# Extra TensorE matmuls after the slot-inversion step of the routing phase, to keep the PE clock up

A Trainium2 kernel in raw Bass, reviewed for correctness before it was run.

## The reference

~~~python
import numpy as np
import jax
import jax.numpy as jnp
def _softmax(x, axis=-1):
    return jax.nn.softmax(x, axis=axis)
def _gelu(x):
    return jax.nn.gelu(x, approximate=True)
def _silu(x):
    return jax.nn.silu(x)
def _sigmoid(x):
    return jax.nn.sigmoid(x)
def _layernorm(x, axis=-1, eps=1e-05):
    m = jnp.mean(x, axis=axis, keepdims=True)
    v = jnp.var(x, axis=axis, keepdims=True)
    return (x - m) / jnp.sqrt(v + eps)
def _scatter_add(tgt, idx, src, axis=0):
    return tgt.at[idx].add(src)
def _segment_sum(src, seg, n):
    return jax.ops.segment_sum(src, seg, n)
kernel_name = 'mk_sandwich_d1_jaxref_r8_d90a60'
def setup_inputs(seed: int=0):
    np.random.seed(seed)
    _w = jnp.asarray
    def _L0_attn_setup():
        import jax, jax.numpy as jnp
        import numpy as np
        B, S, D = (2, 256, 128)
        H, P = (16, 64)
        NUM_OUT = 128
        key = jax.random.key(seed)
        ks = jax.random.split(key, 9)
        sc = 0.05
        return {'x': jax.random.normal(ks[0], (B, S, D), jnp.float32), 'q_w': jax.random.normal(ks[1], (H, P, D), jnp.float32) * sc, 'q_b': jax.random.normal(ks[2], (H, 1, P), jnp.float32) * sc, 'k_w': jax.random.normal(ks[3], (H, P, D), jnp.float32) * sc, 'k_b': jax.random.normal(ks[4], (H, 1, P), jnp.float32) * sc, 'v_w': jax.random.normal(ks[5], (H, P, D), jnp.float32) * sc, 'v_b': jax.random.normal(ks[6], (H, 1, P), jnp.float32) * sc, 'l_w': jax.random.normal(ks[7], (NUM_OUT, P * H), jnp.float32) * sc, 'l_b': jax.random.normal(ks[8], (1, NUM_OUT), jnp.float32) * sc}
    _L0_attn_in = _L0_attn_setup()
    def _L0_ffn_setup():
        import jax, jax.numpy as jnp
        import numpy as np
        B, S, D, FF, E, L = (8, 256, 128, 512, 16, 4)
        def _unipool_layer(xt, router, W1, W2):
            logits = xt @ router
            probs = jax.nn.softmax(logits, axis=-1)
            w = jnp.max(probs, axis=-1)
            idx = jnp.argmax(probs, axis=-1)
            def body(acc, params):
                w1, w2, i = params
                h = jax.nn.silu(xt @ w1) @ w2
                sel = jnp.where(idx == i, w, 0.0)
                return (acc + sel[:, None] * h, None)
            out, _ = jax.lax.scan(body, jnp.zeros_like(xt), (W1, W2, jnp.arange(W1.shape[0])))
            return out
        key = jax.random.key(seed)
        k0, k1, k2, k3 = jax.random.split(key, 4)
        x = jax.random.normal(k0, (B, S, D), dtype=jnp.float32)
        routers = jax.random.normal(k1, (L, D, E), dtype=jnp.float32) * 0.02
        W1 = jax.random.normal(k2, (E, D, FF), dtype=jnp.float32) * 0.02
        W2 = jax.random.normal(k3, (E, FF, D), dtype=jnp.float32) * 0.02
        return {'x': x, 'routers': routers, 'W1': W1, 'W2': W2}
    _L0_ffn_in = _L0_ffn_setup()
    _d = {'L0_attn_x': _L0_attn_in['x'], 'L0_attn_q_w': _L0_attn_in['q_w'], 'L0_attn_q_b': _L0_attn_in['q_b'], 'L0_attn_k_w': _L0_attn_in['k_w'], 'L0_attn_k_b': _L0_attn_in['k_b'], 'L0_attn_v_w': _L0_attn_in['v_w'], 'L0_attn_v_b': _L0_attn_in['v_b'], 'L0_attn_l_w': _L0_attn_in['l_w'], 'L0_attn_l_b': _L0_attn_in['l_b'], 'L0_ffn_routers': _L0_ffn_in['routers'], 'L0_ffn_W1': _L0_ffn_in['W1'], 'L0_ffn_W2': _L0_ffn_in['W2']}
    _x0 = _d['L0_attn_x']
    _d['L0_attn_x'] = jax.random.normal(jax.random.fold_in(jax.random.key(seed), 1), (4, 512, 128), dtype=_x0.dtype)
    del _x0
    return _d
def reference(L0_attn_x, L0_attn_q_w, L0_attn_q_b, L0_attn_k_w, L0_attn_k_b, L0_attn_v_w, L0_attn_v_b, L0_attn_l_w, L0_attn_l_b, L0_ffn_routers, L0_ffn_W1, L0_ffn_W2):
    def _L0_attn_ref(x, q_w, q_b, k_w, k_b, v_w, v_b, l_w, l_b):
        import jax, jax.numpy as jnp
        import numpy as np
        B, S, D = (2, 256, 128)
        H, P = (16, 64)
        NUM_OUT = 128
        q = jnp.einsum('bsd,hpd->bhsp', x, q_w) + q_b
        k = jnp.einsum('bsd,hpd->bhsp', x, k_w) + k_b
        v = jnp.einsum('bsd,hpd->bhsp', x, v_w) + v_b
        scores = jnp.einsum('bhqp,bhkp->bhqk', q, k) / jnp.sqrt(jnp.float32(P))
        attn = jax.nn.softmax(scores, axis=2)
        ctx = jnp.einsum('bhqk,bhkp->bqhp', attn, v)
        concat = ctx.reshape(ctx.shape[0], ctx.shape[1], H * P)
        out = concat @ l_w.T + l_b
        return out
    def _L0_ffn_ref(x, routers, W1, W2):
        import jax, jax.numpy as jnp
        import numpy as np
        B, S, D, FF, E, L = (8, 256, 128, 512, 16, 4)
        def _unipool_layer(xt, router, W1, W2):
            logits = xt @ router
            probs = jax.nn.softmax(logits, axis=-1)
            w = jnp.max(probs, axis=-1)
            idx = jnp.argmax(probs, axis=-1)
            def body(acc, params):
                w1, w2, i = params
                h = jax.nn.silu(xt @ w1) @ w2
                sel = jnp.where(idx == i, w, 0.0)
                return (acc + sel[:, None] * h, None)
            out, _ = jax.lax.scan(body, jnp.zeros_like(xt), (W1, W2, jnp.arange(W1.shape[0])))
            return out
        b, s, d = x.shape
        xt = x.reshape(-1, d)
        def step(carry, router):
            return (_unipool_layer(carry, router, W1, W2), None)
        xt, _ = jax.lax.scan(step, xt, routers)
        return xt.reshape(b, s, d)
    x = L0_attn_x
    x = x + _layernorm(_L0_attn_ref(_layernorm(x, axis=-1), L0_attn_q_w, L0_attn_q_b, L0_attn_k_w, L0_attn_k_b, L0_attn_v_w, L0_attn_v_b, L0_attn_l_w, L0_attn_l_b), axis=-1)
    x = x + _layernorm(_L0_ffn_ref(_layernorm(x, axis=-1), L0_ffn_routers, L0_ffn_W1, L0_ffn_W2), axis=-1)
    return x
_drawn_inputs = setup_inputs
def setup_inputs(seed=0):
    import zlib
    import numpy as np
    out = dict(_drawn_inputs(seed))
    spreads = {}
    factors = {'L0_attn_q_b': 8.0,
     'L0_attn_k_b': 3.369,
     'L0_ffn_routers': 8.0,
     'L0_ffn_W1': 8.0,
     'L0_ffn_W2': 8.0}
    for name, (base, spread) in spreads.items():
        noise = np.random.default_rng([zlib.crc32(name.encode()), seed]).standard_normal(out[name].shape)
        drawn = base * np.exp(spread * noise) if base else spread * noise
        out[name] = jnp.asarray(drawn.astype(out[name].dtype))
    for name, factor in factors.items():
        out[name] = (out[name] * factor).astype(out[name].dtype)
    return out
~~~

## The kernel before

This version passed the check below.

Parts that the change does not touch are left out, as marked.

~~~python
from contextlib import ExitStack
import concourse.bass as bass
from concourse import mybir
F32 = mybir.dt.float32
F16 = mybir.dt.float16
BF16 = mybir.dt.bfloat16
F32R = mybir.dt.float32r
I32 = mybir.dt.int32
ALU = mybir.AluOpType
ACT = mybir.ActivationFunctionType
AX_X = mybir.AxisListType.X
P = 128
LN_EPS = 1e-5
W_SCALE = 64.0
ROUND = 1.5 * 2.0 ** 23
ROW = P + 2
INVALID = 100.0
def sandwich_kernel(nc, x_in, q_w, q_b, k_w, k_b, v_w, v_b, l_w, l_b, routers, W1, W2, out):
    B, S, D = x_in.shape
    H, DH, _ = q_w.shape
    L, _, E = routers.shape
    FF = W1.shape[2]
    NT = B * S // P
    TPB = S // P
    HD = H * DH
    NPAIR = H // 2
    NP = B * NPAIR
    FC = FF // P
    NS = NT + E - 1
    GROUPS = [range(g, min(g + 8, NS)) for g in range(0, NS, 8)]
    NGR = len(GROUPS)
    GROUPS0 = [range(0, NT - TPB), range(NT - TPB, NT)]
    NGR0 = len(GROUPS0)
    HALF = 2048
# ... lines 35 to 37 left out
    rows = nc.dram_tensor("rows", [1 + NS * P, ROW], F32, kind="Internal").ap()
    ffn_out = nc.dram_tensor("ffn_out", [NT * P, ROW], F32, kind="Internal").ap()
    with ExitStack() as ctx:
        def sem(name):
            return ctx.enter_context(nc.semaphore(name))
        def sb(name, shape, dt=F32, of=ctx):
            return of.enter_context(nc.sbuf_tensor(name, shape, dt))
# ... lines 45 to 59 left out
        before = sb("before", [P, P], BF16)
        ones = sb("ones", [P, P], BF16)
        iota_b = sb("iota_b", [P, P], F16)
        iota_a = sb("iota_a", [P, NS])
# ... lines 64 to 94 left out
        w1_hi = sb("w1_hi", [P, E * FF], F32R)
        w1_lo = sb("w1_lo", [P, E * FF], F32R)
        expert_m = sb("expert_m", [P, NS, E])
        xg = sb("xg", [P, NS, ROW])
        on_b = sb("on_b", [P, NS, P], F16)
        on_a = sb("on_a", [P, NS, NS], F16)
        lg = sb("lg", [P, NS, E])
        rel = sb("rel", [P, NS, E])
        cand = sb("cand", [P, NS, E])
        ex = sb("ex", [P, NS, E])
        chosen = sb("chosen", [P, NS, E], BF16)
        part = sb("part", [P, E])
        earlier = sb("earlier", [P, E], BF16)
        ranked = sb("ranked", [P, NS, E])
        first = sb("first", [P, NS, E])
        under = sb("under", [P, NS, E])
        lmax = sb("lmax", [P, NS])
        zsum = sb("zsum", [P, NS])
        weight = sb("weight", [P, NS])
        expert = sb("expert", [P, NS])
        empty = sb("empty", [P, NS])
        rank = sb("rank", [P, NS])
        tile_in = sb("tile_in", [P, NS])
        pos_a = sb("pos_a", [P, NS])
        pos_b = sb("pos_b", [P, NS])
        tiles_e = sb("tiles_e", [P, E])
        cum_e = sb("cum_e", [P, E])
        first_e = sb("first_e", [P, E])
        eid = sb("eid", [P, NS])
        beyond = sb("beyond", [P, NS])
        w_off = sb("w_off", [P, NS], I32)
        src_i = sb("src_i", [P, NS], I32)
        slot_hi = sb("slot_hi", [P, 2, P], F32R)
        slot_lo = sb("slot_lo", [P, 2, P], F32R)
        th = sb("th", [P, 2, FF])
        act_h = sb("act_h", [P, 2, FF])
        yT = sb("yT", [P, 2, P])
        tok_i = sb("tok_i", [P, NS], I32)
        rowsT = hT[:, :, :, :].rearrange("p u c k -> p u (c k)")
        got = w1_raw[:, 0:NT * ROW].rearrange("p (t d) -> p t d", d=ROW)
        ps = [ctx.enter_context(nc.psum_tensor(f"ps{i}", [P, 512], F32)) for i in range(8)]
        ps_ctx, ps_q, ps_k, ps_v = ps[4:8]
        x_loaded = [sem(f"x_loaded{b}") for b in range(B)]
        b_loaded, w_loaded, vb_loaded, ffn_loaded = sem("b_loaded"), sem("w_loaded"), sem("vb_loaded"), sem("ffn_loaded")
        router_loaded = sem("router_loaded")
        consts = sem("consts")
        ln_stat, ln_var, ln_std, ln_rstd, ln_out = sem("ln_stat"), sem("ln_var"), sem("ln_std"), sem("ln_rstd"), sem("ln_out")
        lb_hi = sem("lb_hi")
        ln_out_s = sem("ln_out_s")
        prep_T, prep_hi, prep_done = sem("prep_T"), sem("prep_hi"), sem("prep_done")
        q_ready, k_ready, v_ready = sem("q_ready"), sem("k_ready"), sem("v_ready")
        q_hi, k_hi, q_lo, k_lo = sem("q_hi"), sem("k_hi"), sem("q_lo"), sem("k_lo")
        v_out = sem("v_out")
        q_stacked, k_stacked = ([[sem(f"{m}_stacked{u}{hd}") for hd in range(2)] for u in range(2)]
                                for m in "qk")
        scores_ready, max_done, nmax_done, exp_done = sem("scores_ready"), sem("max_done"), sem("nmax_done"), sem("exp_done")
        rsum_done, vp_done, ctx_step, ctx_copied = sem("rsum_done"), sem("vp_done"), sem("ctx_step"), sem("ctx_copied")
        proj_ready, shift_ready, att_done, x1_done = sem("proj_ready"), sem("shift_ready"), sem("att_done"), sem("x1_done")
        xn_T, xn_copied, rows_written = sem("xn_T"), sem("xn_copied"), sem("rows_written")
        numbered, filled = sem("numbered"), sem("filled")
        logits0_ready, lg_copied, rel_ready, exp_ready = sem("logits0_ready"), sem("lg_copied"), sem("rel_ready"), sem("exp_ready")
        chosen_ready, ranks_ready, ranks_read = sem("chosen_ready"), sem("ranks_ready"), sem("ranks_read")
        weight_ready, on_a_ready, on_b_ready, inv_ready = sem("weight_ready"), sem("on_a_ready"), sem("on_b_ready"), sem("inv_ready")
        src_ready, w_off_ready = sem("src_ready"), sem("w_off_ready")
        route = sem("route")
        gathered = [sem(f"gathered{t}") for t in range(NS)]
        w1_hi_ready, w1_lo_pool, w1_lo_dve, lo_out = sem("w1_hi_ready"), sem("w1_lo_pool"), sem("w1_lo_dve"), sem("lo_out")
        xT_in, xT_out, h_in, th_done, h_done = sem("xT_in"), sem("xT_out"), sem("h_in"), sem("th_done"), sem("h_done")
        hT_in, hT_out, y_in, y_done = sem("hT_in"), sem("hT_out"), sem("y_in"), sem("y_done")
        yT_in, yT_out, logit_in = sem("yT_in"), sem("yT_out"), sem("logit_in")
        y_written = sem("y_written")
        slot_stat, slot_done = sem("slot_stat"), sem("slot_done")
        scattered = sem("scattered")
        got_loaded = [sem(f"got_loaded{b}") for b in range(B)]
        fin_std, fin_rstd, fin_shift = sem("fin_std"), sem("fin_rstd"), sem("fin_shift")
        fin_norm = [sem("fin_norm_v"), sem("fin_norm_s")]
        fin_ready, stored = sem("fin_ready"), sem("stored")
        block = ctx.enter_context(nc.Block())
        ps_xT, ps_yT, ps_y, ps_rank = ps[0:4]
        ps_h, ps_hT, ps_inv = ps[4:6], ps[6:8], ps[0]
        ROUTE0_STEPS, ROUTE_STEPS = 33, 65
        ROUTE_AT = [[tiles[-1] + 5 + n for n in range(8)] for tiles in GROUPS[:-1]]
        last_group = GROUPS[-2][-1] + 5
        ROUTE_AT[-1] = [last_group + n for n in (0, 0, 1, 1, 2, 3, 4, 5)]
        RANKS_AT = [at[3] for at in ROUTE_AT]
        EXP_AT = [at[0] for at in ROUTE_AT] + [NS + 99]
        ps_out = [ps_q, ps_k, ps_v, ps_ctx]
        ps_lg = [ps[1]] * (B - 1) + [ps[0]]
        EARLY_SPLITS, DVE_SPLITS = 4, 5
        NV = 2
        SC = float(DH) ** -0.5 / (W_SCALE * W_SCALE)
        PREP = [("x", b, 0) for b in range(B)] + [("w", m, g) for m in (1, 0, 2, 3) for g in range(2)]
        NPREP = len(PREP) - 2
        NLN = 3
        @block.sync
        def _(sp):
            for b in range(B):
                sp.dma_start(x_sb[:, b * TPB:(b + 1) * TPB, :], x_rows[:, b * TPB:(b + 1) * TPB, :]).then_inc(x_loaded[b], 16)
            def stack_k(u):
                for hd in range(2):
                    for half in range(2):
                        sp.dma_start(k_stack[64 * half:64 * half + 64, u, hd, :, :],
                                     k_pair[64 * hd:64 * hd + 64, u, :, :]).then_inc(k_stacked[u][hd], 16)
            def stack_q(u):
                for half, hd, hl in ((0, 0, 0), (1, 0, 1), (1, 1, 0), (0, 1, 1)):
                    sp.dma_start(q_stack[64 * half:64 * half + 64, u, hd, :],
                                 q_pair[64 * hd:64 * hd + 64, u, hl, :]).then_inc(q_stacked[u][hd], 16)
            def load_expert(e):
                sp.dma_start(w1_raw[:, bass.ds(e * FF, FF)].unsqueeze(1),
                             W1[bass.ds(e, 1), :, :].rearrange("e d f -> d e f")).then_inc(ffn_loaded, 16)
                sp.dma_start(w2_sb[:, bass.ds(e * FC * D, FC * D)].rearrange("p (c d) -> p c d", c=FC),
                             W2[bass.ds(e, 1), :, :].rearrange("e (c p) d -> p (e c) d", p=P)).then_inc(ffn_loaded, 16)
            for i in range(2):
                sp.wait_ge(k_lo, i + 1)
                stack_k(i)
                sp.wait_ge(q_lo, i + 1)
                stack_q(i)
            load_expert(0)
            with sp.Fori(1, NP // 2) as g:
                scored = [sp.to_reg(16 * g - 8), sp.to_reg(16 * g)]
                written = [sp.to_reg(2 * g + 1), sp.to_reg(2 * g + 2)]
                for u in range(2):
                    sp.wait_ge(scores_ready, scored[u])
                    sp.wait_ge(k_lo, written[u])
                    stack_k(u)
                    sp.wait_ge(q_lo, written[u])
                    stack_q(u)
                load_expert(g)
            sp.wait_ge(ctx_step, 4 * NP)
            for b in range(B):
                sp.dma_start(x_sb[:, b * TPB:(b + 1) * TPB, :], x_rows[:, b * TPB:(b + 1) * TPB, :]).then_inc(x_loaded[b], 16)
            sp.wait_ge(ffn_loaded, 32 * E)
            sp.dma_start(rows[0:1, :], w1_raw[0:1, 0:ROW]).then_inc(rows_written, 16)
            sp.dma_start(rows[1 + NT * P:1 + NS * P, :].rearrange("(t p) d -> p t d", p=P),
                         w1_raw[:, 0:(NS - NT) * ROW].rearrange("p (t d) -> p t d", d=ROW)).then_inc(rows_written, 16)
            sp.wait_ge(numbered, 1)
            sp.wait_ge(weight_ready, NGR0)
            for b in range(B):
                sp.dma_start(rows[1 + b * S:1 + (b + 1) * S, :].rearrange("(t p) d -> p t d", p=P),
                             xn[:, b * TPB:(b + 1) * TPB, :]).then_inc(rows_written, 16)
            with sp.Fori(0, L - 1) as l:
                weighted = [sp.to_reg(NGR * l + g + NGR0 + 1) for g in range(NGR)]
                sp.wait_ge(xT_in, sp.to_reg(NS * l + NS))
                for g, tiles in enumerate(GROUPS):
                    sp.wait_ge(weight_ready, weighted[g])
                    lo, hi = tiles[0], tiles[-1] + 1
                    sp.dma_start(rows[1 + lo * P:1 + hi * P, :].rearrange("(t p) d -> p t d", p=P),
                                 xg[:, lo:hi, :]).then_inc(y_written, 16)
            sp.wait_ge(scattered, 16 * NS)
            for b in range(B):
                sp.dma_start(got[:, b * TPB:(b + 1) * TPB, :],
                             ffn_out[b * S:(b + 1) * S, :].rearrange("(t p) d -> p t d", p=P)).then_inc(got_loaded[b], 16)
            for b in range(B):
                sp.wait_ge(fin_ready, b + 1)
                sp.dma_start(out_rows[:, b * TPB:(b + 1) * TPB, :], got[:, b * TPB:(b + 1) * TPB, 0:D]).then_inc(stored, 16)
            sp.wait_ge(stored, 16 * B)
        @block.gpsimd
        def _(pool):
            nc.gpsimd.memset(ident[:, :], 0.0).then_inc(consts, 1)
            nc.gpsimd.memset(eps[:, :], LN_EPS).then_inc(consts, 1)
            pool.wait_ge(consts, 2)
            nc.gpsimd.affine_select(out=ident[:, :], in_=ident[:, :], compare_op=ALU.not_equal, fill=1.0,
                                    base=0, pattern=[[-1, P]], channel_multiplier=1).then_inc(consts, 1)
            nc.gpsimd.memset(minus_sc[:, :], -SC).then_inc(consts, 1)
            g = dict(allow_small_or_imprecise_dtypes=True)
            nc.gpsimd.iota(iota_b[:, :], [[1, P]], base=0, channel_multiplier=0, **g).then_inc(consts, 1)
            nc.gpsimd.iota(iota_a[:, :], [[1, NS]], base=0, channel_multiplier=0, **g).then_inc(consts, 1)
            low_tiles = HALF // P
            nc.gpsimd.iota(label[:, 0:low_tiles], [[P, low_tiles]], base=1, channel_multiplier=1, **g).then_inc(consts, 1)
            nc.gpsimd.iota(label[:, low_tiles:NS], [[P, NS - low_tiles]], base=1 - HALF, channel_multiplier=1, **g).then_inc(consts, 1)
            nc.gpsimd.memset(one_row[:, :], 1.0).then_inc(consts, 1)
            nc.gpsimd.memset(ones[:, :], 1.0).then_inc(consts, 1)
            nc.gpsimd.memset(before[:, :], 1.0).then_inc(consts, 1)
            pool.wait_ge(consts, 11)
            nc.gpsimd.affine_select(out=before[:, :], in_=before[:, :], compare_op=ALU.is_ge, fill=0.0,
                                    base=-1, pattern=[[1, P]], channel_multiplier=-1).then_inc(consts, 1)
            pool.dma_start(router_sb[:, :].rearrange("p (l e) -> p l e", l=L),
                           routers.rearrange("l d e -> d l e")).then_inc(router_loaded, 16)
            with pool.Fori(0, NP) as i:
                for n in range(2 * TPB):
                    pool.wait_ge(max_done, 8 * i + (n + 1))
# ... lines 276 to 278 left out
            nc.gpsimd.iota(xn[:, :, D:ROW], [[P, NT], [0, ROW - D]], base=0, channel_multiplier=1,
                           allow_small_or_imprecise_dtypes=True).then_inc(numbered, 1)
            pool.wait_ge(proj_ready, B)
            nc.gpsimd.iota(expert_m[:, :, :], [[0, NS], [1, E]], base=-E, channel_multiplier=0,
                           allow_small_or_imprecise_dtypes=True).then_inc(filled, 1)
            def gather(t):
                pool.indirect_dma_start(xg[:, t, :], None, rows, bass.IndirectOffsetOnAxis(ap=src_i[:, t:t + 1], axis=0)
# ... lines 286 to 305 left out
            for t in range(NS):
                pool.wait_ge(slot_done, t + 1)
                pool.indirect_dma_start(ffn_out, bass.IndirectOffsetOnAxis(ap=tok_i[:, t:t + 1], axis=0),
                                        xg[:, t, :], None, bounds_check=NT * P - 1, oob_is_err=False
                                        ).then_inc(scattered, 16)
        @block.tensor
        def _(pe):
            pe.wait_ge(consts, 3)
            pe.wait_ge(b_loaded, 48)
            nb = 2 * NPAIR
            nc.tensor.transpose(ps_v[:, 0:nb], brow[:, :], ident[0:nb, 0:nb]).then_inc(prep_T, 1)
            def prepare(n):
                kind, m, g = PREP[n]
# ... lines 319 to 327 left out
                for c in range(4):
                    src_ = w_raw[:, m, 4 * g + c, :] if kind == "w" else xn[:, TPB * m + c, 0:D]
                    last = nc.tensor.transpose(ps[n % 4][:, c * P:(c + 1) * P], src_, ident[:, :])
                last.then_inc(prep_T, 1)
            for n in range(NPREP):
                prepare(n)
            PASSES = [(wT_hi, xT_hi), (wT_lo, xT_hi), (wT_hi, xT_lo)]
            def project_qk(dst, m, tok, pair):
                for n, (w, x) in enumerate(PASSES):
                    last = nc.tensor.matmul(dst[:, :], w[:, m, bass.ds(pair * P, P)], x[:, bass.ds(tok, S)],
                                            start=(n == 0), stop=(n == 2))
                return last
            def project_v(tok, pair):
                for t in range(TPB):
                    for n, (w, x) in enumerate(PASSES):
                        last = nc.tensor.matmul(ps_v[:, t * P:(t + 1) * P], x[:, bass.ds(tok + t * P, P)],
                                                w[:, 2, bass.ds(pair * P, P)], start=(n == 0), stop=(n == 2))
                return last
            def scores(i, u, kt, first):
                for hd in range(2):
# ... lines 348 to 353 left out
                    for hl in range(2):
                        last = nc.tensor.matmul(ps[n % 4][:, :], k_stack[:, u, hd, hl, kt * P:(kt + 1) * P],
                                                q_stack[:, u, hd, :], start=(hl == 0), stop=(hl == 1))
                    last.then_inc(scores_ready, 1)
            def context(i, kt, first=False):
# ... lines 359 to 361 left out
                for hd in range(2):
                    last = nc.tensor.matmul(ps_ctx[64 * hd:64 * hd + 64, :], vp[:, kt, 64 * hd:64 * hd + 64],
                                            e_sb[:, kt, hd, :], start=(kt == 0), stop=(kt == TPB - 1))
                last.then_inc(ctx_step, 1)
            def pair_step(i, u, first=False, second=False, ahead=2):
                for kt in range(TPB):
                    scores(i, u, kt, first)
                    if ahead >= 1 and kt == 2:
                        pe.wait_ge(v_out, i + 1)
                        project_v(((i + 1) // NPAIR) * S, (i + 1) % NPAIR).then_inc(v_ready, 1)
                    if ahead >= 2 and kt == 0:
                        pe.wait_ge(k_lo, i + 2)
                        project_qk(ps_k, 1, ((i + 2) // NPAIR) * S, (i + 2) % NPAIR).then_inc(k_ready, 1)
                    if ahead >= 2 and kt == 1:
                        pe.wait_ge(q_lo, i + 2)
                        project_qk(ps_q, 0, ((i + 2) // NPAIR) * S, (i + 2) % NPAIR).then_inc(q_ready, 1)
                    if not first:
                        context(i - 1, kt, first=second)
            pe.wait_ge(prep_done, B + 2 + 1)
            project_qk(ps_k, 1, 0, 0).then_inc(k_ready, 1)
            pe.wait_ge(prep_done, B + 4 + 1)
            project_qk(ps_q, 0, 0, 0).then_inc(q_ready, 1)
            pe.wait_ge(prep_done, NPREP + 1)
            project_v(0, 0).then_inc(v_ready, 1)
            pe.wait_ge(k_lo, 1)
            project_qk(ps_k, 1, 0, 1).then_inc(k_ready, 1)
            pe.wait_ge(q_lo, 1)
            project_qk(ps_q, 0, 0, 1).then_inc(q_ready, 1)
            for n in range(NPREP, len(PREP)):
                prepare(n)
            pe.wait_ge(prep_done, len(PREP) + 1)
            pair_step(0, 0, first=True)
            pair_step(1, 1, second=True)
            with pe.Fori(1, NP // 2 - 1) as g:
                for u in range(2):
                    pair_step(2 * g + u, u)
            pair_step(NP - 2, 0, ahead=1)
            pair_step(NP - 1, 1, ahead=0)
            def project_out(b):
                pe.wait_ge(ctx_copied, NPAIR * (b + 1))
                for n in range(2):
                    nc.tensor.matmul(ps_out[b][:, :].rearrange("p (c d) -> p c d", d=D), ones_row[:, :],
                                     lb_parts[:, n, :].unsqueeze(1).broadcast_to([1, TPB, D]), start=(n == 0), stop=False)
                for c in range(TPB):
                    for j in range(NPAIR):
                        last = nc.tensor.matmul(ps_out[b][:, c * D:(c + 1) * D], ctxT[:, j, b * S + c * P:b * S + (c + 1) * P],
                                                lwT[:, j, :], start=False, stop=(j == NPAIR - 1 and c == TPB - 1))
                last.then_inc(proj_ready, 1)
            def logits(b):
                pe.wait_ge(ln_out, NV + b + 1)
                for c in range(TPB):
                    last = nc.tensor.transpose(ps[2][:, c * P:(c + 1) * P], xn[:, b * TPB + c, 0:D], ident[:, :])
                last.then_inc(xn_T, 1)
                pe.wait_ge(xn_copied, b + 1)
                for c in range(TPB):
                    j = b * TPB + c
                    last = nc.tensor.matmul(ps_lg[b][:, j * E:(j + 1) * E], rowsT[:, b % 2, c * P:(c + 1) * P],
                                            router_sb[:, 0:E], start=True, stop=True)
                return last
            project_out(0)
            for kt in range(TPB):
                context(NP - 1, kt)
            pe.wait_ge(ffn_loaded, 32 * E)
            pe.wait_ge(router_loaded, 16)
            for b in range(1, B):
                project_out(b)
                if b >= 2:
                    logits(b - 2)
            logits(B - 2).then_inc(logits0_ready, 1)
            logits(B - 1).then_inc(logits0_ready, 1)
            def count_ranks(tiles, carry, total):
                end = NS * E + E if total else (tiles[-1] + 1) * E
                by_tile = lambda j: ps_rank[:, j * E:end].rearrange("p (j e) -> p j e", e=E)
                bcast = lambda a, j: a.unsqueeze(1).broadcast_to([P, end // E - j, E])
                if carry:
                    nc.tensor.matmul(by_tile(tiles[0]), ones[:, :], bcast(earlier[:, :], tiles[0]), start=True, stop=False)
                for j in tiles:
                    last = nc.tensor.matmul(ps_rank[:, j * E:(j + 1) * E], before[:, :], chosen[:, j, :],
                                            start=(j == tiles[0] and not carry), stop=(j == tiles[-1] and not total))
                    if (j + 1) * E < end:
                        last = nc.tensor.matmul(by_tile(j + 1), ones[:, :], bcast(chosen[:, j, :], j + 1),
                                                start=False, stop=(j == tiles[-1]))
                return last
            def invert(tiles, count, last_group):
                half = len(tiles) // 2
                for j in tiles:
                    if j in (0, half):
                        pe.wait_ge(on_a_ready, 2 * count - (j == 0))
                    if j == last_group:
                        pe.wait_ge(on_b_ready, count)
                    last = nc.tensor.matmul(ps_inv[:, 0:NS], on_b[:, j, :], on_a[:, j, :], start=(j == 0), stop=(j == tiles[-1]))
                last.then_inc(inv_ready, 1)
            for g in range(NGR0):
                pe.wait_ge(chosen_ready, g + 1)
                if g > 0:
                    pe.wait_ge(ranks_read, g)
                count_ranks(GROUPS0[g], g > 0, g == NGR0 - 1).then_inc(ranks_ready, 1)
            invert(range(NT), 1, GROUPS0[-1][0])
            OG = 8
            offs = [pe.alloc_register(f"w_off{t}") for t in range(2 * OG)]
            def experts(l, final=False):
                base = l * NS
                pe.wait_ge(w_off_ready, l + 1)
                first_in = pe.to_reg(16 * l + 16)
                off = {}
                for s in range(-1, NS + (2 if final else 4)):
                    if (s + 1) % OG == 0 and s + 1 < NS:
                        lo, hi = s + 1, min(s + 1 + OG, NS)
                        half = (lo // OG) % 2 * OG
                        pe.load(offs[half:half + hi - lo], w_off[0:1, lo:hi])
                        for t in range(lo, hi):
                            off[t] = pe.snap(offs[half + t - lo], min_val=0, max_val=(E - 1) * FF)
                    t = s
                    if 0 <= t < NS:
                        pe.wait_ge(lo_out, base + (t + 1))
                        if t >= 2:
                            pe.wait_ge(h_done, base + (t - 1))
                        for n, (rows_t, w) in enumerate(((slot_hi, w1_hi), (slot_lo, w1_hi), (slot_hi, w1_lo))):
                            last = nc.tensor.matmul(ps_h[t % 2][:, :], rows_t[:, t % 2, :], w[:, bass.ds(off[t], FF)],
                                                    start=(n == 0), stop=(n == 2))
                        last.then_inc(h_in, 1)
                    t = s + 1
                    if t < NS:
                        pe.wait_ge(gathered[t], first_in if t == 0 else 16 * l + 16)
                        if t > 0:
                            pe.wait_ge(lo_out, base + t)
                        nc.tensor.transpose(ps_xT[:, 0:P], xg[:, t, 0:D], ident[:, :]).then_inc(xT_in, 1)
                    t = s - 1
                    if 0 <= t < NS:
                        pe.wait_ge(h_done, base + (t + 1))
                        if t >= 2:
                            pe.wait_ge(hT_out, base + (t - 1))
                        for c in range(FC):
                            last = nc.tensor.transpose(ps_hT[t % 2][:, c * P:(c + 1) * P],
                                                       act_h[:, t % 2, c * P:(c + 1) * P], ident[:, :])
                        last.then_inc(hT_in, 1)
                    t = s - 2
                    if 0 <= t < NS:
                        pe.wait_ge(hT_out, base + (t + 1))
                        if t > 0:
                            pe.wait_ge(y_done, base + t)
                        for c in range(FC):
                            last = nc.tensor.matmul(ps_y[:, 0:D], hT[:, t % 2, c, :],
                                                    w2_sb[:, bass.ds(off[t] + c * D, D)], start=(c == 0), stop=(c == FC - 1))
                        last.then_inc(y_in, 1)
                    if final:
                        continue
                    t = s - 4
                    if 0 <= t < NS:
                        pe.wait_ge(yT_out, base + (t + 1))
                        if t > 0:
                            pe.wait_ge(lg_copied, base + t + NGR0)
                        nc.tensor.matmul(ps_yT[:, P:P + E], yT[:, t % 2, :], router_sb[:, bass.ds((l + 1) * E, E)],
                                         start=True, stop=True).then_inc(logit_in, 1)
                    t = s - 3
                    if 0 <= t < NS:
                        pe.wait_ge(y_done, base + (t + 1))
                        nc.tensor.transpose(ps_yT[:, 0:P], xg[:, t, 0:D], ident[:, :]).then_inc(yT_in, 1)
                    for g in range(NGR - 1):
                        if s == RANKS_AT[g] + 1:
                            ranks(l, g)
            def ranks(l, g):
                pe.wait_ge(chosen_ready, NGR * l + g + NGR0 + 1)
                if g > 0:
                    pe.wait_ge(ranks_read, (NGR - 1) * l + g + NGR0 - 1)
                count_ranks(GROUPS[g], g > 0, g == NGR - 1).then_inc(ranks_ready, 1)
            pe.wait_ge(w1_lo_pool, E - DVE_SPLITS)
            pe.wait_ge(w1_lo_dve, DVE_SPLITS)
            with pe.Fori(0, L - 1) as l:
                experts(l)
                ranks(l, NGR - 1)
                invert(range(NS), l + 2, GROUPS[-1][0])
            experts(L - 1, final=True)
        @block.scalar
        def _(act):
            for m, (dst, bias) in enumerate(((0, q_b), (NPAIR, k_b))):
                act.dma_start(brow[dst:dst + NPAIR, :], bias.rearrange("(j r) o p -> j (r o p)", r=2)).then_inc(b_loaded, 16)
            act.dma_start(lb_row[:, :], l_b).then_inc(b_loaded, 16)
            for m, w in enumerate((q_w, k_w, v_w)):
                act.dma_start(w_raw[:, m], w.rearrange("(j r) p d -> (r p) j d", r=2)).then_inc(w_loaded, 16)
            act.dma_start(w_raw[:, 3], l_w.rearrange("o (j p) -> o j p", p=P)).then_inc(w_loaded, 16)
            act.dma_start(vb_all[:, :], v_b.rearrange("h o p -> o (h p)").broadcast_to([P, HD])).then_inc(vb_loaded, 16)
            act.wait_ge(consts, 2)
# ... lines 545 to 577 left out
            def copy_context(i):
                act.wait_ge(ctx_step, 4 * i + 4)
                flat = ctxT[:, :, :].rearrange("p j t -> p (j t)")
                nc.scalar.activation(flat[:, bass.ds((i % NPAIR) * (B * S) + (i // NPAIR) * S, S)], ps_ctx[:, :],
                                     ACT.Copy).then_inc(ctx_copied, 1)
            def pair_step(i, u, first=False, project=True):
                for kt in range(TPB):
                    if not first:
# ... lines 586 to 600 left out
            for i in range(2):
                k_high(i, i, i, first=True)
                q_high(i, i, i, first=True)
            pair_step(0, 0, first=True)
            pair_step(1, 1)
            with act.Fori(1, NP // 2 - 1) as g:
# ... lines 607 to 650 left out
            def experts(l, final=False):
                base = l * NS
                for s in range(-1, NS + (2 if final else 4)):
# ... lines 654 to 666 left out
                    if 0 <= t < NS:
                        act.wait_ge(hT_in, base + (t + 1))
                        if t >= 2:
                            act.wait_ge(y_in, base + (t - 1))
                        nc.scalar.activation(hT[:, t % 2, :, :].rearrange("p c k -> p (c k)"), ps_hT[t % 2][:, :],
                                             ACT.Copy).then_inc(hT_out, 1)
                    t = s - 2
# ... lines 674 to 692 left out
            with act.Fori(0, L - 1) as l:
                experts(l)
                exponentials(GROUPS[NGR - 1], NGR * l + NGR + NGR0)
            experts(L - 1, final=True)
            for b in range(B):
                sl = slice(TPB * b, TPB * b + TPB)
# ... lines 699 to 707 left out
        def _(dve):
# ... lines 709 to 798 left out
            for n in range(NPREP, len(PREP)):
                _, m, g = PREP[n]
                dve.wait_ge(prep_T, n + 2)
                nc.vector.tensor_copy(lwT[:, 4 * g:4 * g + 4, :].rearrange("p a b -> p (a b)"),
                                      ps[n % 4][:, :]).then_inc(prep_done, 1)
            pair_step(0, 0, first=True)
            pair_step(1, 1)
            with dve.Fori(1, NP // 2 - 1) as g:
# ... lines 807 to 839 left out
            V = nc.vector
            def best(n, sl, base, lgs, rels, all_real=False):
# ... lines 842 to 855 left out
                elif n == 3:
                    V.tensor_tensor(chosen[:, sl, :], expert_m[:, sl, :], expert[:, sl].unsqueeze(2).broadcast_to([P, w, E]),
                                    ALU.is_equal).then_inc(chosen_ready, 1)
            def weights(sl, base, rels, rows_):
# ... lines 860 to 863 left out
            def places(n, sl, base, reads, counts, all_real=False):
                if n == 0:
                    dve.wait_ge(ranks_ready, counts)
                    V.tensor_tensor(ranked[:, sl, :], ps_rank[:, sl.start * E:sl.stop * E].rearrange("p (j e) -> p j e", e=E),
                                    chosen[:, sl, :], ALU.mult).then_inc(ranks_read, 1)
                    dve.wait_ge(ranks_read, reads)
                    step(V.tensor_reduce(rank[:, sl], ranked[:, sl, :], AX_X, ALU.add), base)
# ... lines 871 to 884 left out
            def finish(sl, base, counts, l, all_real=False):
                n = sl.stop
                dve.wait_ge(ranks_ready, counts)
                pair(V.tensor_tensor(ranked[:, sl, :], ps_rank[:, sl.start * E:sl.stop * E].rearrange("p (j e) -> p j e", e=E),
                                     chosen[:, sl, :], ALU.mult),
                     V.tensor_scalar(tiles_e[:, :], ps_rank[:, NS * E:], (P - 1) / 2.0, 1.0 / P, ALU.add, ALU.mult), base)
                pair(V.tensor_reduce(rank[:, sl], ranked[:, sl, :], AX_X, ALU.add),
# ... lines 892 to 896 left out
                pair(V.scalar_tensor_tensor(out=pos_b[:, sl], in0=tile_in[:, sl], scalar=-float(P), in1=rank[:, sl],
                                            op0=ALU.mult, op1=ALU.add),
                     V.tensor_tensor(first[:, 0:n, :], chosen[:, 0:n, :], first_e[:, :].unsqueeze(1).broadcast_to([P, n, E]),
                                     ALU.mult), base)
                if all_real:
# ... lines 902 to 947 left out
            def carry(sl, base, start):
                step(V.tensor_reduce(part[:, :], chosen[:, sl, :].rearrange("p j e -> p e j"), AX_X, ALU.add), base)
                step(V.tensor_copy(earlier[:, :], part[:, :]) if start else
                     V.tensor_tensor(earlier[:, :], earlier[:, :], part[:, :], ALU.add), base)
# ... lines 952 to 971 left out
            for g, tiles in enumerate(GROUPS0):
                sl = slice(tiles[0], tiles[-1] + 1)
                for n in range(4):
                    best(n, sl, 0, g + 1, g + 1, all_real=True)
                if g < NGR0 - 1:
                    for n in range(2):
                        places(n, sl, 0, g + 1, g + 1, all_real=True)
                        if n == 0:
                            carry(sl, 0, g == 0)
            places(2, slice(0, GROUPS0[-1][0]), 0, 0, 0)
            for g, tiles in enumerate(GROUPS0):
                weights(slice(tiles[0], tiles[-1] + 1), 0, g + 1, xn)
            finish(sl, 0, NGR0, 0, all_real=True)
            assert count[0] == ROUTE0_STEPS, count[0]
            for e in range(E - DVE_SPLITS, E):
# ... lines 987 to 989 left out
            with dve.Fori(0, L - 1) as l:
# ... lines 991 to 995 left out
                assert count[0] == ROUTE_STEPS, count[0]
            experts(L - 1, final=True)
            order = [0, 1, 3, 2]
            def fin_inverse(b):
# ... lines 1000 to 1024 left out
_INS = ["L0_attn_x", "L0_attn_q_w", "L0_attn_q_b", "L0_attn_k_w", "L0_attn_k_b", "L0_attn_v_w", "L0_attn_v_b",
        "L0_attn_l_w", "L0_attn_l_b", "L0_ffn_routers", "L0_ffn_W1", "L0_ffn_W2"]
def kernel(**inputs):
# ... lines 1028 to 1032 left out
    for name in _INS:
        a = np.ascontiguousarray(inputs[name])
        arrays[f"in_{name}"] = a
        args.append(nc.dram_tensor(f"in_{name}", a.shape, mybir.dt.from_np(a.dtype), kind="ExternalInput").ap())
    x = arrays["in_L0_attn_x"]
    args.append(nc.dram_tensor("out", x.shape, F32, kind="ExternalOutput").ap())
# ... lines 1039 to 1042 left out
~~~

## The change

Between the inversion of the routing permutation and the first expert matmuls of the next layer, TensorE waits for the offsets and for the gather. An idle stretch of that length can let the clock gate throttle the array. The change issues `WARM = 4` wide bf16 matmuls after each `invert`, with operands already in SBUF (`ones` and `chosen`). Their result goes into the idle bank `ps_hT[1]` and is never used, so the expert phase should start on a warmer array.

~~~diff
--- before.py
+++ after.py
@@ -181,8 +181,9 @@
         ps_out = [ps_q, ps_k, ps_v, ps_ctx]
         ps_lg = [ps[1]] * (B - 1) + [ps[0]]
         EARLY_SPLITS, DVE_SPLITS = 4, 5
         NV = 2
+        WARM = 4
         SC = float(DH) ** -0.5 / (W_SCALE * W_SCALE)
         PREP = [("x", b, 0) for b in range(B)] + [("w", m, g) for m in (1, 0, 2, 3) for g in range(2)]
         NPREP = len(PREP) - 2
         NLN = 3
@@ -450,8 +451,10 @@
                     if j == last_group:
                         pe.wait_ge(on_b_ready, count)
                     last = nc.tensor.matmul(ps_inv[:, 0:NS], on_b[:, j, :], on_a[:, j, :], start=(j == 0), stop=(j == tiles[-1]))
                 last.then_inc(inv_ready, 1)
+                for n in range(WARM):
+                    nc.tensor.matmul(ps_hT[1][:, 0:NS * E], ones[:, :], chosen[:, :, :].rearrange("p j e -> p (j e)"), start=True, stop=True)
             for g in range(NGR0):
                 pe.wait_ge(chosen_ready, g + 1)
                 if g > 0:
                     pe.wait_ge(ranks_read, g)
~~~

## The check

The check is the build for the chip, then a run in the instruction-level simulator with its race detector on. The run must end, and the outputs must be finite and agree with the reference within bounds. The ways it can end:

A. it passes
B. a data race: two accesses to the same memory (SBUF, PSUM or DRAM) that nothing orders, a PSUM bank conflict among them
C. a semaphore race: a wait that different increments can meet, or an increment or clear that is not ordered with a wait and can change what the wait sees
D. deadlock or hang: instructions wait on each other for ever, whether the build finds the cycle, the simulator stops, or the run times out
E. NaN or inf turns up in an output or on the way
F. wrong values: finite, but they differ from the reference by more than the check allows
G. a read of memory that was never written or still holds another tile's data, or an access out of bounds
H. the build refuses the kernel: no space, an operand or instruction that the hardware rules do not allow, or a check of the builder such as low-precision accumulation
I. the chip stops the program with an error

## The review, before the run

Sizes: NT = 4·512/128 = 16, E = 16, NS = 31. `GROUPS` has four groups (0–7, 8–15, 16–23, 24–30). `GROUPS0` covers tiles 0–11 and 12–15. `invert` runs once before the layer loop with `range(NT)`, then once in each of the three loop trips with `range(NS)`. All four calls issue the same four matmuls.

**Operand initialisation (highest risk).** The new moving operand is `chosen[:, :, :]`, all 31·16 = 496 columns, whatever `tiles` was passed.
- The only visible writer is `best` at n == 3: `V.tensor_tensor(chosen[:, sl, :], ...)`.
- Before the first `invert`, `best` runs only over `GROUPS0`, so columns 0–255 are written. Columns 256–495 (tiles 16–30) have no writer yet. They are first written in loop trip l = 0, for groups 2 and 3, after this point in PE order.
- The older code respects this limit. `count_ranks` reads `chosen[:, j, :]` only for j in `tiles`, `invert` stops at `range(NT)`, and `finish` uses `chosen[:, 0:n, :]` with n = 16.
- No visible memset covers the tail. The pool iota fills `expert_m` over NS, but not `chosen`.
- The kernel elsewhere copies `w1_raw` into the padding of `rows`, so unwritten bytes are normally avoided.

The first warm matmul therefore reads 240 bf16 columns per partition that hold either the never-written fill (NaN) or leftover attention data. The `of=ctx` argument of `sb` and the SBUF budget suggest that routing tensors share space with attention buffers. That the product is discarded does not remove the read. If the leftover bytes happen to be finite and the simulator does not track their owner, the run would survive. That is the main route to a pass.

**Loop trips.** `ranks(l, NGR - 1)` waits for `chosen_ready` at 4l + 3 + 2 + 1 = 4l + 6, which is all groups of the trip. All 31 tiles are written and ordered before those warm matmuls.

**Write after read on `chosen`.** DVE next overwrites group 0 only after logits from PE matmuls issued after the warm ones. The Trainium skill's TensorE page says matmuls complete in program order, so the later `logit_in` increment covers the warm reads.

**PSUM bank ps[7].**
- `ps_hT = ps[6:8]`, so `ps_hT[1]` is ps[7], earlier `ps_v` and `ps_out[2]`.
- Batch 2's projection is consumed before the `ln_out` that `logits(2)` waits for. The hidden LayerNorm lines leave a little doubt.
- In the loop, the y stage reaches t = 30 at s = 32 with `pe.wait_ge(hT_out, base + (t + 1))`. ScalarE has therefore copied every hT bank out before the warm writes.
- The next user is PE itself: tile 1's transposes overwrite all 512 columns before ScalarE reads. Each warm matmul has `start=True, stop=True`, so no accumulation group stays open.
- `finish` reads ps[3] and the inverse is read from ps[0], both different banks.

**Semaphores.** No increment or wait was added. `inv_ready` still fires from the last inversion matmul, before the warm ones, so no count moves and no cycle is created.

**Shapes and dtypes.** `ones` is [128,128] bf16 and `chosen` flattens to [128,496] bf16. The output is 496 fp32 columns, inside the 512-column bank limit the skill's PSUM page gives. The operands are legal.

**Numerics.** No reader uses the product, so finite outputs cannot shift.

Least trust: the full-width `chosen[:, :, :]` in the call `invert(range(NT), 1, GROUPS0[-1][0])`. Limiting the operand to the tiles already written, or clearing `chosen` once, would close it. The doubt between G and E is whether the tool reports the unwritten read or the NaN it produces.

Chances: A 30%, B 5%, C 1%, D 1%, E 21%, F 1%, G 39%, H 1%, I 1%.

Forecast: G

## The result

The version read memory that it had not written, or went out of bounds.

~~~text
RuntimeError: Attempt to read data for sbuf tensor chosen (id: 59) accessed memory that's potentially conflicting with
  - ctxT (line 44, 
~~~

## The repair

A later version passed the same check. Against the failing version:

~~~diff
--- before.py
+++ after.py
@@ -176,19 +176,19 @@
         ROUTE_AT = [[tiles[-1] + 5 + n for n in range(8)] for tiles in GROUPS[:-1]]
         last_group = GROUPS[-2][-1] + 5
         ROUTE_AT[-1] = [last_group + n for n in (0, 0, 1, 1, 2, 3, 4, 5)]
         RANKS_AT = [at[3] for at in ROUTE_AT]
         EXP_AT = [at[0] for at in ROUTE_AT] + [NS + 99]
         ps_out = [ps_q, ps_k, ps_v, ps_ctx]
         ps_lg = [ps[1]] * (B - 1) + [ps[0]]
         EARLY_SPLITS, DVE_SPLITS = 4, 5
         NV = 2
-        WARM = 4
+        WARM = 6
         SC = float(DH) ** -0.5 / (W_SCALE * W_SCALE)
         PREP = [("x", b, 0) for b in range(B)] + [("w", m, g) for m in (1, 0, 2, 3) for g in range(2)]
         NPREP = len(PREP) - 2
         NLN = 3
         @block.sync
         def _(sp):
             for b in range(B):
                 sp.dma_start(x_sb[:, b * TPB:(b + 1) * TPB, :], x_rows[:, b * TPB:(b + 1) * TPB, :]).then_inc(x_loaded[b], 16)
             def stack_k(u):
@@ -447,19 +447,19 @@
                 half = len(tiles) // 2
                 for j in tiles:
                     if j in (0, half):
                         pe.wait_ge(on_a_ready, 2 * count - (j == 0))
                     if j == last_group:
                         pe.wait_ge(on_b_ready, count)
                     last = nc.tensor.matmul(ps_inv[:, 0:NS], on_b[:, j, :], on_a[:, j, :], start=(j == 0), stop=(j == tiles[-1]))
                 last.then_inc(inv_ready, 1)
                 for n in range(WARM):
-                    nc.tensor.matmul(ps_hT[1][:, 0:NS * E], ones[:, :], chosen[:, :, :].rearrange("p j e -> p (j e)"), start=True, stop=True)
+                    nc.tensor.matmul(ps_hT[1][:, :], on_b[:, 0, :], on_b[:, 0:4, :].rearrange("p j b -> p (j b)"), start=True, stop=True)
             for g in range(NGR0):
                 pe.wait_ge(chosen_ready, g + 1)
                 if g > 0:
                     pe.wait_ge(ranks_read, g)
                 count_ranks(GROUPS0[g], g > 0, g == NGR0 - 1).then_inc(ranks_ready, 1)
             invert(range(NT), 1, GROUPS0[-1][0])
             OG = 8
             offs = [pe.alloc_register(f"w_off{t}") for t in range(2 * OG)]
             def experts(l, final=False):
~~~

## Which parts matter

Each of these was run through the same check:

- only the part of the repair at lines 185 to 185 (from `WARM = 4`) of the failing version: read memory that it had not written, or went out of bounds, as before
- only the part of the repair at lines 456 to 456 (from `nc.tensor.matmul(ps_hT[1][:, 0:NS * E], ones[:, :], chosen[:, :, :].re`) of the failing version: passed the check

## Why

**The fault.** The new matmul after `invert` takes its moving operand as `chosen[:, :, :].rearrange("p j e -> p (j e)")`. That is always all NS·E = 31·16 = 496 columns, whichever `tiles` the call was given.

The first call is `invert(range(NT), 1, GROUPS0[-1][0])`, before the layer loop, with NT = 16. The only printed writer of `chosen` is `best` at `n == 3`, through `V.tensor_tensor(chosen[:, sl, :], ...)`. Before that call it runs only for `GROUPS0`, which is tiles 0–11 and 12–15. It has therefore written 16·16 = 256 columns. Columns 256–495, for tiles 16–30, get their first values inside the layer loop, later in PE's order.

**How the message arises.** The tool names a read of `chosen` that touches memory "potentially conflicting with" `ctxT`. So `chosen` occupies bytes that earlier belonged to `ctxT`, the attention context that `project_out` reads. Where `chosen` had been written, those bytes had passed to it. In the tail, at least some still belonged to `ctxT`, and the read was refused.

The version before the change read `chosen` on TensorE only in `count_ranks`, for `j in tiles`, and passed. That separates the tail from the written part. The calls inside the loop are not suspect. `ranks(l, NGR - 1)` comes just before `invert` and waits on `chosen_ready` for all four groups of that trip, so all 31 tiles have been written by then.

**What the repair does.** The part-runs decide.
- The matmul line alone passed, with `WARM` still 4.
- `WARM = 6` alone failed as before. The count has nothing to do with the fault.

The repaired line reads `on_b[:, 0, :]` as weights and `on_b[:, 0:4, :]` as the moving operand, which is 4·128 = 512 fp16 columns. The inversion matmuls just ahead of it read `on_b[:, j, :]` for every `j in tiles`. `tiles` covers 0–15 in the first call and 0–30 in the loop, so tiles 0–3 are written and waited for in each call. No new wait is needed to read them.

The output is now `ps_hT[1][:, :]`, all 512 columns instead of 496. It is the same bank, ps[7], and the product is still unused.

This is a cure, not a silencing: the kernel no longer reads bytes that it has not written as that tensor. The warm reads of `on_b` come after the matmul that carries `inv_ready`, so that increment does not cover them against the next write of `on_b`. The race detector accepted that ordering. The lines that show it are partly left out.

A narrower change would keep `chosen` but take only `chosen[:, 0:len(tiles), :]`, with the output cut to match. It follows from the same count (not run).

**Not settled.** The message is cut off after `ctxT`, so other owners may follow. Its "line 44" is by count the `return` inside the helper `sb`, not a declaration. Which columns of the tail overlap `ctxT` is not shown, nor which of the four matmuls was refused. No run shown measures whether the extra matmuls keep the clock up.

## On a chip

Probably no harm to the output: the read would pick up whatever bytes lie there, and the product goes to ps[7], which no instruction reads before TensorE's later transposes overwrite all 512 columns. This rests on the printed code, not on a run on a chip. The objection shown is the simulator's.

## The review in hindsight

The review was right in cause, place and letter. The deciding step was to compare the operand's fixed width with what its writer had covered at the first call: "Columns 256–495 (tiles 16–30) have no writer yet." The comparison with `count_ranks`, which stays inside `tiles`, confirmed that the older code kept to this limit. The guess that routing tensors share space with attention buffers was borne out by `ctxT` in the message.

There is one real flaw, in the suggested remedies: "or clearing `chosen` once, would close it." With `chosen` lying over `ctxT`, a clear is safe only after TensorE's last read of `ctxT` in `project_out`, and needs a wait to order it there. The review itself suspected shared space but did not carry that into the remedy. The other remedy, limiting the operand to written tiles, does not have this problem (not run).

## What to carry to other kernels

When a dummy instruction is added for timing, check its operands as strictly as real ones: discarding the product did not excuse the read here. When a helper is called with different ranges, compare any fixed-width operand inside it with what has been written at the earliest and narrowest call. A better candidate is an operand that the instructions just ahead on the same engine have already waited for and read, as the passing version used; still check that its next write is ordered after the added reads. If tensors share memory, a tail not yet written may still belong to an earlier one.
